# A change to a kernel

A Trainium2 kernel in raw Bass. Each change is traced through the code before it is run; then its result is given, and at the end why.

## The inputs

The reference program's inputs, by name, type and shape:

~~~text
x: float32 [12500, 32]
src: int32 [400000]
dst: int32 [400000]
edge_attr_3: float32 [400000, 3]
edge_attr_32: float32 [400000, 32]
edge_attr_4: float32 [400000, 4]
edge_attr_5: float32 [400000, 5]
edge_attr_8: float32 [400000, 8]
edge_weight1: float32 [400000, 1]
L0_gnn_W1: float32 [32, 64]
L0_gnn_b1: float32 [64]
L0_gnn_W2: float32 [64, 256]
L0_gnn_b2: float32 [256]
L0_gnn_si_w0: float32 [8, 8]
L0_gnn_si_w1: float32 [8, 8]
L1_gnn_W: float32 [6, 8, 8]
L2_gnn_W1: float32 [32, 64]
L2_gnn_b1: float32 [64]
L2_gnn_W2: float32 [64, 32]
L2_gnn_b2: float32 [32]
L3_gnn_W1: float32 [8, 64]
L3_gnn_b1: float32 [64]
L3_gnn_W2: float32 [64, 64]
L3_gnn_b2: float32 [64]
L3_gnn_W3: float32 [64, 256]
L3_gnn_b3: float32 [256]
L3_gnn_Ws: float32 [8, 8]
L3_gnn_Wv: float32 [8, 8]
~~~

## The kernel

This version passes the check below. Parts that the changes do not touch are left out, as marked.

~~~python
from contextlib import ExitStack
import concourse.bass as bass
import numpy as np
from concourse import mybir
F32 = mybir.dt.float32
I32 = mybir.dt.int32
U32 = mybir.dt.uint32
ALU = mybir.AluOpType
ACT = mybir.ActivationFunctionType
AX = mybir.AxisListType.X
DVE_ONLY = [mybir.EngineType.DVE]
NODES, EDGES, FEAT, MUL = 12500, 400000, 32, 8
P = 128
TILES = 5
BLOCK = TILES * P
SLOTS = 4
REAL_BLOCKS = EDGES // BLOCK
TURNS = -(-REAL_BLOCKS // SLOTS)
BLOCKS = TURNS * SLOTS
WINDOW = 64
ACC = NODES + WINDOW
HID = 64
WPATHS = 4 * MUL * MUL
HARM = 9
OUTER = 4 * FEAT + 5 * 3 * MUL
OCH = 125
NT = 125
GROUP = 4
GN = NT * GROUP
# ... lines 30 to 35 stand in the diff
    a = a.reshape((BLOCKS, TILES, P) + a.shape[1:])
    a = np.moveaxis(a, 1, 2)
    return np.ascontiguousarray(np.concatenate([a, a[:SLOTS]]))
def edge_major(a):
    a = np.concatenate([a, np.zeros((BLOCKS * BLOCK - EDGES, a.shape[1]), a.dtype)])
    a = np.moveaxis(a.reshape(BLOCKS, BLOCK, -1), 1, 2)
    return np.ascontiguousarray(np.concatenate([a, a[:SLOTS]]))
def path_columns(w, order):
    w = w.reshape(-1, 4, MUL, MUL)
    vv_s, ss_s, s_v, v_v = (w[:, p] for p in order)
    scalars = np.stack([vv_s, ss_s], 1)
    return np.ascontiguousarray(np.concatenate([
# ... lines 48 to 53 stand in the diff
    for c in range(3):
        m[MUL + c::3, MUL + c::3] = w1
    return m
def coupling(l1, l2, l3):
    from math import factorial as f, sqrt
    def su2(j1, m1, j2, m2, j3, m3):
# ... lines 60 to 87 left out
def coupling_layout(w):
# ... lines 89 to 91 left out
    for path, (le, ln, lo) in enumerate(cg):
        c = cg[le, ln, lo]
        for a in range(2 * le + 1):
            for m in range(2 * ln + 1):
                for k in range(2 * lo + 1):
                    for i in range(MUL):
                        feat = i if ln == 0 else MUL + 3 * i + m
# ... lines 99 to 110 left out
        sb = lambda name, shape, dt=F32: ctx.enter_context(nc.sbuf_tensor(name, shape, dt))
# ... lines 112 to 117 left out
            "acc": sb("acc", [P, 2, ACC]),
            "local": sb("local", [P, BLOCKS, TILES]),
            "iota0": sb("iota0", [P, WINDOW]),
            "lo": sb("lo", [1, BLOCKS]),
            "passes": sb("passes", [1, 1], I32),
            "ident": sb("ident", [P, P]),
# ... lines 124 to 139 left out
def setup(nc, a, k, lo_row, span_row):
    with ExitStack() as ctx:
        sb = lambda name, shape, dt=F32: ctx.enter_context(nc.sbuf_tensor(name, shape, dt))
        sem = lambda name: ctx.enter_context(nc.semaphore(name))
# ... lines 144 to 157 left out
        with nc.Block() as block:
            @block.sync
            def _(sp):
# ... lines 161 to 169 left out
                sp.dma_start(k["lo"][:, :], lo_row).then_inc(lo_loaded, 16)
                sp.dma_start(lo_all[:, :], lo_row.broadcast_to([P, BLOCKS])).then_inc(lo_loaded, 16)
                sp.dma_start(spans[:, :], span_row).then_inc(spans_loaded, 16)
            @block.gpsimd
            def _(pool):
                pool.memset(k["ident"][:, :], 0.0).then_inc(made, 1)
                pool.wait_ge(made, 1)
                pool.affine_select(out=k["ident"][:, :], in_=k["ident"][:, :], compare_op=ALU.not_equal, fill=1.0,
                                   base=0, pattern=[[-1, P]], channel_multiplier=1).then_inc(made, 1)
# ... lines 179 to 182 left out
            def _(dve):
# ... lines 184 to 188 left out
                dve.tensor_reduce(lowest[:, :], by_block_f[:, :, :], AX, ALU.min).then_inc(found, 1)
                dve.tensor_reduce(highest[:, :], by_block_f[:, :, :], AX, ALU.max).then_inc(found, 1)
# ... lines 191 to 193 left out
                dve.tensor_reduce(span_max[:, :], span[:, :], AX, ALU.max).then_inc(found, 1)
# ... lines 195 to 203 left out
                dve.tensor_reduce(widest[:, :], spans[:, :], AX, ALU.max).then_inc(found, 1)
                dve.wait_ge(found, 10)
                dve.tensor_copy(k["passes"][:, :], widest[:, :]).then_inc(found, 1)
                dve.wait_ge(found, 11)
def hold(engine, sem, value, passed):
    engine.wait_ge(sem, value)
    engine.sem_inc(passed, 1)
class Turns:
    def __init__(self, engine, k):
        self.engine = engine
        self.passes = engine.value_load(k["passes"][0:1, 0:1], min_val=0, max_val=NODES) // WINDOW + 1
    def flat(self):
        return self.engine.Fori(0, self.passes * TURNS, 1)
def load_blocks(sp, k, loads, used, loaded, ended):
    def fill(slot, block):
        for dst, src in loads:
            sp.dma_start(dst[slot], src(block)).then_inc(loaded[slot], 16)
    turns = Turns(sp, k)
    for s in range(SLOTS):
        fill(s, 0 * SLOTS + s)
    with sp.Fori(0, turns.passes, 1) as p:
        with sp.Fori(0, TURNS, 1) as i:
            for s in range(SLOTS):
                sp.wait_ge(used, (p * TURNS + i) * SLOTS + s + 1)
# ... lines 228 to 230 left out
def gather_rows(pool, k, table, idx, rows, loaded, per_load, gathered, started):
    turns = Turns(pool, k)
    with turns.flat() as g:
        for s in range(SLOTS):
            hold(pool, loaded[s], (g + 1) * per_load, started)
            for t in range(TILES):
                pool.indirect_dma_start(rows[s][:, t, :], None, table,
                                        bass.IndirectOffsetOnAxis(ap=idx[s][:, t:t + 1].bitcast(U32), axis=0))\
                    .then_inc(gathered[s], 16)
class Windows:
    def __init__(self, dve, k, iota, base_f, base, stepped, parts):
# ... lines 242 to 260 stand in the diff
            self.k["local"][:, bass.ds(block, 1), :].rearrange("p b t -> p (b t)")[:, :, None]
            .broadcast_to([P, TILES, WINDOW]), ALU.is_equal)
def nc_values(nc, row):
# ... lines 264 to 288 stand in the diff
        loaded, gathered = [sem(f"loaded{s}") for s in range(SLOTS)], [sem(f"gathered{s}") for s in range(SLOTS)]
# ... lines 290 to 308 stand in the diff
                load_blocks(sp, k, [
                    ([x[:, :] for x in idx], lambda b: one(a["src_blocks"], b)),
                    ([x[:, :, :].rearrange("p t c -> p (t c)") for x in sh],
                     lambda b: one(a["sh4"], b, "b p t c -> p (b t c)")),
                    ([x[:, :] for x in feat], lambda b: one(a[feats], b)),
                ], msg_ready, loaded, ended)
            @block.gpsimd
            def _(pool):
# ... lines 317 to 336 stand in the diff
                            pe.wait_ge(hidden_ready, (b + 1) * PER_BLOCK)
                            if not (isinstance(b, int) and b == 0):
                                pe.wait_ge(w_used, b - 1)
                        mm = pe.matmul(banks[bank][:, t * WPATHS:(t + 1) * WPATHS],
                                       hidden[slot][:, t * P:(t + 1) * P], w_out[:, :], start=True, stop=True)
                        if t == TILES - 1:
# ... lines 343 to 387 stand in the diff
                block_act(1, 1)
                with turns.flat() as g:
                    for s in range(SLOTS):
                        block_act(g * SLOTS + s + 2, (s + 2) % SLOTS)
# ... lines 392 to 411 stand in the diff
                            harm = h[:, :, 1:4][:, :, None, :].broadcast_to([P, TILES, MUL, 3])
                            vecs = x[:, :, MUL:].rearrange("p t (i m) -> p t i m", m=3)
                            win.one_hot(onehot[s], i * SLOTS + s).then_inc(vec, 1)
                            dve.wait_ge(gathered[s], g * (16 * TILES) + 16 * TILES)
                            dve.wait_ge(loaded[s], g * 48 + 48)
                            dve.tensor_tensor(vsh[:, :, :, :], vecs, harm, ALU.mult).then_inc(vec, 1)
                            dve.tensor_tensor(scaled[:, :, MUL:], x[:, :, :],
                                              h[:, :, 0:1].broadcast_to([P, TILES, FEAT]), ALU.mult).then_inc(vec, 1)
                            dve.wait_ge(vec, n * VEC + 2)
                            dve.tensor_reduce(scaled[:, :, 0:MUL], vsh[:, :, :, :], AX, ALU.add).then_inc(vec, 1)
                            dve.wait_ge(w_ready, n + 1)
                            w = banks[s % 2][:, 0:TILES * WPATHS].rearrange("p (t n) -> p t n", t=TILES)
# ... lines 424 to 453 stand in the diff
def coupled_edges(nc, a, k, table):
    with ExitStack() as ctx:
        sb = lambda n, shape, dt=F32: ctx.enter_context(nc.sbuf_tensor(f"coupled_{n}", shape, dt))
        sem = lambda n: ctx.enter_context(nc.semaphore(f"coupled_{n}"))
        ring = lambda n, shape, dt=F32: [sb(f"{n}{s}", shape, dt) for s in range(SLOTS)]
# ... lines 459 to 465 stand in the diff
        started, ended = sem("started"), sem("ended")
        with nc.Block() as block:
            @block.sync
            def _(sp):
                load_blocks(sp, k, [
                    ([x[:, :] for x in idx], lambda b: one(a["src_blocks"], b)),
# ... lines 472 to 475 left out
            def _(pool):
                gather_rows(pool, k, table, idx, rows, loaded, 32, gathered, started)
            @block.tensor
            def _(pe):
                turns = Turns(pe, k)
                pe.wait_ge(ones, 2 * SLOTS)
                with turns.flat() as g:
                    for s in range(SLOTS):
                        n = g * SLOTS + s
                        if s == 0:
                            pe.wait_ge(summed, n)
                        else:
                            pe.wait_ge(summed, n - 1)
                        pe.wait_ge(msg_ready, n + 1)
                        for c in range(2):
                            for t in range(TILES):
                                mm = pe.matmul(win_ps[s % 2][0:OCH, c * WINDOW:(c + 1) * WINDOW],
                                               prod[s][:, t, c * OCH:(c + 1) * OCH], onehot[s][:, t, :],
                                               start=(t == 0), stop=(t == TILES - 1))
                        mm.then_inc(spread, 1)
            @block.vector
            def _(dve):
                for s in range(SLOTS):
                    dve.memset(prod[s][:, :, OUTER:OUTER + 1], 1.0).then_inc(ones, 1)
                    dve.memset(prod[s][:, :, OUTER + 1:], 0.0).then_inc(ones, 1)
                win = Windows(dve, k, iota, base_f, base, stepped, (P, 2))
                turns = Turns(dve, k)
                def add_window(n, s, at):
                    dve.wait_ge(summed, n)
                    dve.wait_ge(spread, n + 1)
                    dst = k["acc"][0:OCH, :, bass.ds(at, WINDOW)]
                    dve.tensor_tensor(dst, dst, win_ps[s % 2][0:OCH, 0:2 * WINDOW].rearrange("p (c w) -> p c w", c=2),
                                      ALU.add).then_inc(summed, 1)
# ... lines 509 to 515 stand in the diff
                            win.one_hot(onehot[s], i * SLOTS + s)
                            dve.wait_ge(gathered[s], g * (16 * TILES) + 16 * TILES)
                            dve.wait_ge(loaded[s], g * 32 + 32)
                            dve.tensor_tensor(
                                prod[s][:, :, 0:4 * FEAT].rearrange("p t (c f) -> p t c f", c=4),
                                h[:, :, 0:4][:, :, :, None].broadcast_to([P, TILES, 4, FEAT]),
                                x[:, :, None, :].broadcast_to([P, TILES, 4, FEAT]), ALU.mult)
                            dve.tensor_tensor(
# ... lines 524 to 526 left out
                                .then_inc(msg_ready, 1)
                            if s > 0:
                                add_window(n - 1, s - 1, bases[s - 1])
                        add_window(g * SLOTS + (SLOTS - 1), SLOTS - 1, bases[SLOTS - 1])
                    win.next_window(p)
def conv_edges(nc, a, k, name, table):
    with ExitStack() as ctx:
        sb = lambda n, shape, dt=F32: ctx.enter_context(nc.sbuf_tensor(f"{name}_{n}", shape, dt))
        sem = lambda n: ctx.enter_context(nc.semaphore(f"{name}_{n}"))
# ... lines 536 to 542 stand in the diff
        started, ended = sem("started"), sem("ended")
        with nc.Block() as block:
            @block.sync
            def _(sp):
                load_blocks(sp, k, [([x[:, :] for x in idx], lambda b: one(a["src_blocks"], b))],
                            spread, loaded, ended)
            @block.gpsimd
            def _(pool):
                gather_rows(pool, k, table, idx, rows, loaded, 16, gathered, started)
            @block.tensor
            def _(pe):
                turns = Turns(pe, k)
                with turns.flat() as g:
                    for s in range(SLOTS):
                        n = g * SLOTS + s
                        if s == 0:
                            pe.wait_ge(summed, n)
                        else:
                            pe.wait_ge(summed, n - 1)
                        pe.wait_ge(msg_ready, n + 1)
                        pe.wait_ge(gathered[s], g * (16 * TILES) + 16 * TILES)
                        for t in range(TILES):
                            mm = pe.matmul(win_ps[s % 2][0:FEAT, 0:WINDOW], rows[s][:, t, :], onehot[s][:, t, :],
                                           start=(t == 0), stop=(t == TILES - 1))
                        mm.then_inc(spread, 1)
            @block.vector
            def _(dve):
                win = Windows(dve, k, iota, base_f, base, stepped, (FEAT, 1))
                turns = Turns(dve, k)
                def add_window(n, s, at):
                    dve.wait_ge(summed, n)
                    dve.wait_ge(spread, n + 1)
                    dst = k["acc"][0:FEAT, 0, bass.ds(at, WINDOW)]
                    dve.tensor_tensor(dst, dst, win_ps[s % 2][0:FEAT, 0:WINDOW], ALU.add).then_inc(summed, 1)
# ... lines 577 to 583 stand in the diff
                            if s > 0:
                                add_window(n - 1, s - 1, bases[s - 1])
                        add_window(g * SLOTS + (SLOTS - 1), SLOTS - 1, bases[SLOTS - 1])
                    win.next_window(p)
def node_rows(t, g):
    return t.rearrange("(g q p) f -> g p q f", q=GROUP, p=NT)[bass.ds(g, 1)].rearrange("g p q f -> p (g q) f")
class Steps:
    def __init__(self, dve, done, per_group, g, before=0):
        self.dve, self.done, self.base, self.n = dve, done, g * per_group + before, 0
# ... lines 593 to 596 left out
    def wait(self, n):
        self.dve.wait_ge(self.done, self.base + n)
NORM_DVE = 9
def normalise(nc, step, dve, b, root_ready, g):
    wide = [NT, GROUP, FEAT]
    over = lambda t: t[:, :, None].broadcast_to(wide)
    step.wait(step(dve.tensor_reduce(b["mean"][:, :], b["y"][:, :, :], AX, ALU.add)))
    step.wait(step(dve.tensor_scalar(b["mean"][:, :], b["mean"][:, :], 1.0 / FEAT, None, ALU.mult)))
    step.wait(step(dve.tensor_tensor(b["y"][:, :, :], b["y"][:, :, :], over(b["mean"]), ALU.subtract)))
    step.wait(step(dve.tensor_tensor(b["sq"][:, :, :], b["y"][:, :, :], b["y"][:, :, :], ALU.mult)))
    n = step(dve.tensor_reduce(b["var"][:, :], b["sq"][:, :, :], AX, ALU.add))
    dve.wait_ge(root_ready, g + 1)
    step.wait(step(dve.reciprocal(b["rstd"][:, :], b["root"][:, :])))
# ... lines 610 to 614 left out
def node_phase(nc, name):
    ctx = ExitStack()
    sb = lambda n, shape, dt=F32: ctx.enter_context(nc.sbuf_tensor(f"{name}_{n}", shape, dt))
    sem = lambda n: ctx.enter_context(nc.semaphore(f"{name}_{n}"))
    psum = lambda n, shape: ctx.enter_context(nc.psum_tensor(f"{name}_{n}_ps", shape, F32))
    return ctx, sb, sem, psum
def weighted_nodes(nc, a, k, name, x_in, x_out, self_w, agg_scale, self_scale):
# ... lines 622 to 628 stand in the diff
        own_loaded, x_loaded, xt_ready, mixed, own_ready = (sem(n) for n in ("own_loaded", "x_loaded", "xt_ready", "mixed", "own_ready"))
        copied, done, root_ready, stored = sem("copied"), sem("done"), sem("root_ready"), sem("stored")
        STEPS = 8
        with nc.Block() as block:
# ... lines 633 to 638 stand in the diff
                    sp.dma_start(node_rows(x_out, g), b["xn"][:, :, :]).then_inc(stored, 16)
                    sp.wait_ge(stored, g * 16 + 16)
                    sp.dma_start(x[:, :, :], node_rows(x_in, next_group(g))).then_inc(x_loaded, 16)
                sp.wait_ge(x_loaded, 16 * (GROUPS + 1))
                sp.wait_ge(stored, 16 * GROUPS)
            @block.tensor
# ... lines 645 to 669 stand in the diff
                    nc.scalar.activation(b["root"][:, :], b["var"][:, :], ACT.Sqrt, scale=1.0 / FEAT,
# ... lines 671 to 677 stand in the diff
                    dve.wait_ge(mixed, g + 1)
                    dve.wait_ge(stored, g * 16)
                    step.wait(step(dve.tensor_tensor(
                        b["y"][:, :, :], y_ps[:, 0:GROUP * FEAT].rearrange("p (q f) -> p q f", q=GROUP),
                        x[:, :, :], ALU.add)))
                    normalise(nc, step, dve, b, root_ready, g)
def next_group(g):
    return (g + 1) % GROUPS
def coupled_nodes(nc, a, k, x_in, x_out, u_out):
    ctx, sb, sem, psum = node_phase(nc, "coupled_nodes")
    with ctx:
        x, sums = sb("x", [NT, GROUP, FEAT]), sb("sums", [OCH, 2, GN])
# ... lines 690 to 692 left out
        y_ps = psum("y", [NT, 512])
        mix_loaded, mix_ready, x_loaded, mixed = sem("mix_loaded"), sem("mix_ready"), sem("x_loaded"), sem("mixed")
        copied, done, root_ready, stored, rootd_ready = sem("copied"), sem("done"), sem("root_ready"), sem("stored"), sem("rootd_ready")
        STEPS = 11
        with nc.Block() as block:
            @block.sync
            def _(sp):
# ... lines 700 to 711 left out
            def _(pe):
                pe.wait_ge(mix_ready, 1)
                with pe.Fori(0, GROUPS, 1) as g:
                    pe.wait_ge(copied, g * 2 + 2)
                    pe.wait_ge(done, g * STEPS)
                    for q in range(GROUP):
                        for c in range(2):
                            mm = pe.matmul(y_ps[:, q * (FEAT + 1):(q + 1) * (FEAT + 1)], sums[:, c, q * NT:(q + 1) * NT],
                                           mix[:, c, :], start=(c == 0), stop=(c == 1))
                    mm.then_inc(mixed, 1)
            @block.scalar
            def _(act):
                with act.Fori(0, GROUPS, 1) as g:
                    act.wait_ge(mixed, g)
                    for c in range(2):
                        nc.scalar.activation(sums[:, c, :], k["acc"][0:OCH, c, bass.ds(g * GN, GN)], ACT.Copy)\
                          .then_inc(copied, 1)
# ... lines 729 to 731 left out
                    nc.scalar.activation(b["root"][:, :], b["var"][:, :], ACT.Sqrt, scale=1.0 / FEAT,
                                         bias=k["eps"][0:NT, 0:1]).then_inc(root_ready, 1)
            @block.vector
            def _(dve):
                dve.wait_ge(mix_loaded, 32)
                dve.tensor_tensor(mix[:, :, :], mix[:, :, :], coef[:, :, :], ALU.mult).then_inc(mix_ready, 1)
                with dve.Fori(0, GROUPS, 1) as g:
                    step = Steps(dve, done, STEPS, g)
# ... lines 740 to 744 left out
                    step.wait(step(dve.tensor_scalar(deg[:, :], y[:, :, FEAT], 1.0, None, ALU.add)))
# ... lines 746 to 748 left out
                    step.wait(step(dve.reciprocal(dinv, root_d[:, :])))
                    step(dve.tensor_tensor(u[:, :, :], b["xn"][:, :, :],
                                           dinv[:, :, None].broadcast_to([NT, GROUP, FEAT]), ALU.mult))
def conv1_nodes(nc, a, k, u_in, u_out):
    ctx, sb, sem, psum = node_phase(nc, "conv1_nodes")
    with ctx:
        u, sums = sb("u", [NT, GROUP, FEAT]), sb("sums", [FEAT, GN])
# ... lines 756 to 758 left out
        params, u_loaded, copied, turned, done, stored = (sem(n) for n in ("params", "u_loaded", "copied", "turned", "done", "stored"))
        STEPS, TURNED, COPIED = 3, 4, 3
        with nc.Block() as block:
# ... lines 762 to 805 left out
            def _(dve):
                with dve.Fori(0, GROUPS, 1) as g:
# ... lines 808 to 813 left out
                    step.wait(step(dve.tensor_tensor(z[:, :, :], as_rows(agg_ps), u[:, :, :], ALU.add)))
# ... lines 815 to 818 left out
def conv2_nodes(nc, a, k, u_in, x_in, x_out):
    ctx, sb, sem, psum = node_phase(nc, "conv2_nodes")
    with ctx:
        u, x, sums = sb("u", [NT, GROUP, FEAT]), sb("x", [NT, GROUP, FEAT]), sb("sums", [FEAT, GN])
        z, bias = sb("z", [NT, GROUP, FEAT]), sb("bias", [NT, FEAT])
        b = norm_buffers(sb)
        agg_ps = psum("agg", [NT, 512])
        params, loaded, copied, turned, done, root_ready, stored = (
            sem(n) for n in ("params", "loaded", "copied", "turned", "done", "root_ready", "stored"))
        STEPS = 12
        with nc.Block() as block:
            @block.sync
            def _(sp):
                sp.dma_start(bias[:, :], a["L2_gnn_b2"].rearrange("(o n) -> o n", o=1).broadcast_to([NT, FEAT]))\
                  .then_inc(params, 16)
# ... lines 834 to 844 left out
            def _(pe):
                pe.wait_ge(params, 16)
                with pe.Fori(0, GROUPS, 1) as g:
                    pe.wait_ge(done, g * STEPS)
                    pe.wait_ge(copied, g + 1)
                    for q in range(GROUP):
                        mm = pe.matmul(agg_ps[:, q * FEAT:(q + 1) * FEAT], sums[:, q * NT:(q + 1) * NT],
                                       k["ident"][0:FEAT, 0:FEAT], start=True, stop=True)
                    mm.then_inc(turned, 1)
            @block.scalar
            def _(act):
                with act.Fori(0, GROUPS, 1) as g:
                    act.wait_ge(turned, g)
                    nc.scalar.activation(sums[:, :], k["acc"][0:FEAT, 0, bass.ds(g * GN, GN)], ACT.Copy).then_inc(copied, 1)
                    act.wait_ge(done, g * STEPS + 10)
                    nc.scalar.activation(b["root"][:, :], b["var"][:, :], ACT.Sqrt, scale=1.0 / FEAT,
                                         bias=k["eps"][0:NT, 0:1]).then_inc(root_ready, 1)
            @block.vector
            def _(dve):
                dve.wait_ge(params, 16)
                with dve.Fori(0, GROUPS, 1) as g:
                    step = Steps(dve, done, STEPS, g)
# ... lines 867 to 871 left out
                    step.wait(step(dve.tensor_tensor(
                        z[:, :, :], agg_ps[:, 0:GROUP * FEAT].rearrange("p (q f) -> p q f", q=GROUP), u[:, :, :], ALU.add)))
                    step.wait(step(dve.tensor_tensor(z[:, :, :], z[:, :, :], dinv, ALU.mult)))
                    step.wait(step(dve.tensor_tensor(z[:, :, :], z[:, :, :], bias[:, None, :].broadcast_to(wide), ALU.add)))
                    step.wait(step(dve.tensor_scalar(z[:, :, :], z[:, :, :], 0.0, None, ALU.max)))
                    step.wait(step(dve.tensor_tensor(b["y"][:, :, :], z[:, :, :], x[:, :, :], ALU.add)))
                    normalise(nc, step, dve, b, root_ready, g)
def kernel(**inputs):
    import concourse.bacc as bacc
    from concourse.bass_utils import run_bass_kernel_spmd
    v = {n: np.asarray(x) for n, x in inputs.items()}
    coef, mix = coupling_layout(v["L1_gnn_W"])
    dst = np.concatenate([v["dst"], np.full(BLOCKS * BLOCK - EDGES, -1, v["dst"].dtype)])
    arrays = {
        "x": v["x"], "dst": v["dst"],
        "dst_lanes": np.ascontiguousarray(dst.reshape(BLOCKS * TILES, P).T),
# ... lines 888 to 896 stand in the diff
        "L3_gnn_W3": path_columns(v["L3_gnn_W3"], (1, 0, 2, 3)),
        "L3_gnn_b3": path_columns(v["L3_gnn_b3"][None], (1, 0, 2, 3))[0],
    }
    for n in ("L0_gnn_W1", "L0_gnn_b1", "L2_gnn_W1", "L2_gnn_b1", "L2_gnn_W2", "L2_gnn_b2",
              "L3_gnn_W1", "L3_gnn_b1", "L3_gnn_W2", "L3_gnn_b2"):
# ... lines 902 to 909 left out
~~~

## The check

Each version is built for the chip and then run in the instruction-level simulator with its race detector on. The run must end, and the outputs must be finite and agree with the reference within bounds. A version can fail by a data race, a semaphore race, a deadlock, NaN or inf, wrong values, a read of memory that it has not written, or a refusal by the build. The simulator fills memory that was never written with NaN and refuses most reads of bytes that still belong to an earlier tile.

## Change 1, to the kernel above

~~~diff
--- before.py
+++ after.py
@@ -30,6 +30,8 @@
 GROUPS = NODES // GN
 EPS = 1e-5
 HALF = BLOCK // 2
+TO_S, V_V = 2 * MUL * MUL, 3 * MUL * MUL // 2
+WCH = (TO_S + V_V + 3 * MUL) // 2
 LO_SPLIT = REAL_BLOCKS // 125
 def edge_order(a, fill=0):
     a = np.concatenate([a, np.full((BLOCKS * BLOCK - EDGES,) + a.shape[1:], fill, a.dtype)])
@@ -48,6 +50,16 @@
         scalars.transpose(0, 3, 1, 2).reshape(len(w), 2 * MUL * MUL),
         s_v.transpose(0, 2, 1).reshape(len(w), MUL * MUL),
         v_v.transpose(0, 2, 1).reshape(len(w), MUL * MUL)], 1))
+def half_rows(blocks):
+    b, n, _ = blocks.shape
+    return np.ascontiguousarray(blocks.reshape(b, n, 2, HALF).transpose(0, 2, 1, 3)).reshape(b, 2 * n, HALF)
+def message_sums():
+    m = np.zeros((2 * WCH, FEAT), np.float32)
+    vector = np.arange(3 * MUL).reshape(MUL, 3) + MUL
+    m[np.arange(TO_S), np.repeat(np.arange(MUL), 2 * MUL)] = 1
+    m[TO_S + np.arange(V_V), np.repeat(vector.T.reshape(-1), MUL // 2)] = 1
+    m[TO_S + V_V + np.arange(3 * MUL), vector.reshape(-1)] = 1
+    return m.reshape(2, WCH, FEAT)
 def irrep_blocks(w0, w1):
     m = np.zeros((FEAT, FEAT), w0.dtype)
     m[:MUL, :MUL] = w0
@@ -242,19 +254,22 @@
         self.dve, self.k, self.iota, self.base_f, self.base, self.stepped = dve, k, iota, base_f, base, stepped
         dve.memset(k["acc"][0:parts[0], 0:parts[1], :], 0.0).then_inc(stepped, 1)
         dve.tensor_copy(iota[:, :], k["iota0"][:, :]).then_inc(stepped, 1)
-        dve.tensor_copy(base_f[:, :], k["lo"][:, :]).then_inc(stepped, 1)
-        dve.tensor_copy(base[:, :, :].rearrange("o i s -> o (i s)"), k["lo"][:, :]).then_inc(stepped, 1)
+        dve.memset(base_f[:, :], float(NODES)).then_inc(stepped, 1)
+        dve.wait_ge(stepped, 3)
+        dve.tensor_copy(base_f[:, 1:BLOCKS + 1], k["lo"][:, :]).then_inc(stepped, 1)
         dve.wait_ge(stepped, 4)
+        dve.tensor_copy(base[:, :], base_f[:, :]).then_inc(stepped, 1)
+        dve.wait_ge(stepped, 5)
     def next_window(self, p):
         dve = self.dve
         dve.tensor_scalar(self.iota[:, :], self.iota[:, :], float(WINDOW), None, ALU.add).then_inc(self.stepped, 1)
         dve.tensor_scalar(self.base_f[:, :], self.base_f[:, :], float(WINDOW), float(NODES), ALU.add, ALU.min)\
            .then_inc(self.stepped, 1)
-        dve.wait_ge(self.stepped, p * 3 + 6)
-        dve.tensor_copy(self.base[:, :, :].rearrange("o i s -> o (i s)"), self.base_f[:, :]).then_inc(self.stepped, 1)
         dve.wait_ge(self.stepped, p * 3 + 7)
-    def bases(self, i):
-        return nc_values(self.k["nc"], self.base[0:1, bass.ds(i, 1), :].rearrange("o i s -> o (i s)"))
+        dve.tensor_copy(self.base[:, :], self.base_f[:, :]).then_inc(self.stepped, 1)
+        dve.wait_ge(self.stepped, p * 3 + 8)
+    def bases(self, block, count=SLOTS):
+        return nc_values(self.k["nc"], self.base[0:1, bass.ds(block + 1, count)])
     def one_hot(self, dst, block):
         return self.dve.tensor_tensor(
             dst[:, :, :], self.iota[:, None, :].broadcast_to([P, TILES, WINDOW]),
@@ -264,25 +279,25 @@
     return nc.values_load_multi_w_load_instructions(row, engines=DVE_ONLY, min_val=0, max_val=NODES)[1]
 def weighted_edges(nc, a, k, name, table, feats, fan_in, weights, biases, func):
     deep = len(weights) == 3
-    layers = len(weights) - 1
+    halves = 2 if deep else 1
+    fan_rows = halves * fan_in
     with ExitStack() as ctx:
         sb = lambda n, shape, dt=F32: ctx.enter_context(nc.sbuf_tensor(f"{name}_{n}", shape, dt))
         sem = lambda n: ctx.enter_context(nc.semaphore(f"{name}_{n}"))
         ring = lambda n, shape, dt=F32: [sb(f"{n}{s}", shape, dt) for s in range(SLOTS)]
         psum = lambda n, shape: ctx.enter_context(nc.psum_tensor(f"{name}_{n}_ps", shape, F32))
-        idx, feat, sh = ring("idx", [P, TILES], I32), ring("feat", [fan_in, BLOCK]), ring("sh", [P, TILES, 4])
-        rows, onehot, msg = ring("rows", [P, TILES, FEAT]), ring("onehot", [P, TILES, WINDOW]), ring("msg", [P, TILES, FEAT])
-        hidden = ring("hidden", [HID + 1, BLOCK])
-        first = sb("first", [HID, HALF])
-        w_in, w_mid, w_out = sb("w_in", [fan_in, HID]), sb("w_mid", [HID, HID]), sb("w_out", [HID + 1, WPATHS])
-        b_in, b_mid = sb("b_in", [HID, 1]), sb("b_mid", [HID, 1])
-        iota, base_f, base = sb("iota", [P, WINDOW]), sb("base_f", [1, BLOCKS]), sb("base", [1, TURNS, SLOTS], I32)
+        idx, feat, sh = ring("idx", [P, TILES], I32), ring("feat", [fan_rows, BLOCK // halves]), ring("sh", [P, TILES, 4])
+        rows, onehot, prod = ring("rows", [P, TILES, FEAT]), ring("onehot", [P, TILES, WINDOW]), ring("prod", [P, TILES, 2 * WCH])
+        hidden = ring("hidden", [P, BLOCK])
+        first = sb("first", [P, HALF])
+        w_in, w_mid, w_out = sb("w_in", [fan_rows, halves * HID]), sb("w_mid", [P, 2, HID]), sb("w_out", [P, WPATHS])
+        b_in, b_mid = sb("b_in", [halves * HID, 1]), sb("b_mid", [HID, 1])
+        iota, base_f, base = sb("iota", [P, WINDOW]), sb("base_f", [1, BLOCKS + SLOTS]), sb("base", [1, BLOCKS + SLOTS], I32)
         vsh = sb("vsh", [P, TILES, MUL, 3])
         scaled = sb("scaled", [P, TILES, MUL + FEAT])
-        to_s = sb("to_s", [P, TILES, MUL, 2 * MUL])
-        to_v = sb("to_v", [P, TILES, 4 * MUL, MUL])
-        sums = sb("sums", [P, TILES, 4 * MUL])
-        s_sh = sb("s_sh", [P, TILES, MUL, 3])
+        s_v = sb("s_v", [P, TILES, MUL, MUL])
+        v_v = sb("v_v", [P, TILES, 3 * MUL, MUL])
+        sums = sb("sums", [P, TILES, MUL])
         banks = [psum("weights0", [P, 3 * 512]), psum("weights1", [P, 3 * 512])]
         hid_ps = psum("hid", [P, 512])
         win_ps = psum("win", [P, 512])
@@ -290,19 +305,24 @@
         params, ones = sem("params"), sem("ones")
         pre_ready, hidden_ready = sem("pre_ready"), sem("hidden_ready")
         w_ready, w_used = sem("w_ready"), sem("w_used")
-        vec, crossed, summed, msg_ready = sem("vec"), sem("crossed"), sem("summed"), sem("msg_ready")
+        vec, summed, msg_ready = sem("vec"), sem("summed"), sem("msg_ready")
         spread, stepped = sem("spread"), sem("stepped")
-        started, ended, held = sem("started"), sem("ended"), sem("held")
-        PARAMS = 16 * 2 * len(weights)
-        PER_BLOCK = 2 * layers
+        started, ended, held, zeroed = sem("started"), sem("ended"), sem("held"), sem("zeroed")
+        PARAMS = 16 * (4 if not deep else 9)
+        PER_BLOCK = 3 if deep else 2
         VEC = 6
+        ZEROED = SLOTS + 3
         with nc.Block() as block:
             @block.sync
             def _(sp):
-                sp.dma_start(w_in[:, :], a[weights[0]]).then_inc(params, 16)
-                sp.dma_start(b_in[:, :], a[biases[0]].rearrange("(h o) -> h o", o=1)).then_inc(params, 16)
+                sp.wait_ge(ones, ZEROED)
+                for h in range(halves):
+                    sp.dma_start(w_in[h * fan_in:(h + 1) * fan_in, h * HID:(h + 1) * HID], a[weights[0]]).then_inc(params, 16)
+                    sp.dma_start(b_in[h * HID:(h + 1) * HID, :], a[biases[0]].rearrange("(h o) -> h o", o=1))\
+                      .then_inc(params, 16)
                 if deep:
-                    sp.dma_start(w_mid[:, :], a[weights[1]]).then_inc(params, 16)
+                    for h in range(2):
+                        sp.dma_start(w_mid[h * HID:(h + 1) * HID, h, :], a[weights[1]]).then_inc(params, 16)
                     sp.dma_start(b_mid[:, :], a[biases[1]].rearrange("(h o) -> h o", o=1)).then_inc(params, 16)
                 sp.dma_start(w_out[0:HID, :], a[weights[-1]]).then_inc(params, 16)
                 sp.dma_start(w_out[HID:HID + 1, :], a[biases[-1]].rearrange("(o n) -> o n", o=1)).then_inc(params, 16)
@@ -317,20 +337,17 @@
                 gather_rows(pool, k, table, idx, rows, loaded, 48, gathered, started)
             @block.tensor
             def _(pe):
-                def hidden_mm(b, slot, half, layer):
-                    n = b * PER_BLOCK + layers * half + layer
-                    cols = slice(half * HALF, half * HALF + HALF)
-                    if layer == 0:
-                        if isinstance(n, int) and n == 0:
-                            pe.wait_ge(params, PARAMS)
-                        else:
-                            pe.wait_ge(hidden_ready, n + 1 - layers)
-                        pe.matmul(hid_ps[0:HID, 0:HALF], w_in[:, :], feat[slot][:, cols], start=True, stop=True)\
-                          .then_inc(pre_ready, 1)
+                def hidden_mm(b, slot, u):
+                    if isinstance(b, int) and b * PER_BLOCK + u == 0:
+                        pe.wait_ge(params, PARAMS)
                     else:
-                        hold(pe, hidden_ready, n, held)
-                        pe.matmul(hid_ps[HID:2 * HID, 0:HALF], w_mid[:, :], first[:, :], start=True, stop=True)\
-                          .then_inc(pre_ready, 1)
+                        hold(pe, hidden_ready, b * PER_BLOCK + u, held)
+                    if deep and u > 0:
+                        mm = pe.matmul(hid_ps[0:HID, 0:HALF], w_mid[:, u - 1, :], first[:, :], start=True, stop=True)
+                    else:
+                        mm = pe.matmul(hid_ps[0:halves * HID, 0:HALF], w_in[:, :], feat[slot][:, u * HALF:(u + 1) * HALF],
+                                       start=True, stop=True)
+                    mm.then_inc(pre_ready, 1)
                 def weight_mm(b, slot, bank, tiles):
                     for t in tiles:
                         if t == 0:
@@ -343,45 +360,46 @@
                             mm.then_inc(w_ready, 1)
                 def both(b_h, slot_h, turn_h, b_w, slot_w, bank_w):
                     pe.wait_ge(loaded[slot_h], turn_h * 48 + 48)
-                    hidden_mm(b_h, slot_h, 0, 0)
+                    hidden_mm(b_h, slot_h, 0)
                     weight_mm(b_w, slot_w, bank_w, [0, 1])
-                    if deep:
-                        hidden_mm(b_h, slot_h, 0, 1)
-                    hidden_mm(b_h, slot_h, 1, 0)
+                    hidden_mm(b_h, slot_h, 1)
                     weight_mm(b_w, slot_w, bank_w, [2, 3])
                     if deep:
-                        hidden_mm(b_h, slot_h, 1, 1)
+                        hidden_mm(b_h, slot_h, 2)
                     weight_mm(b_w, slot_w, bank_w, [4])
                 turns = Turns(pe, k)
-                pe.wait_ge(ones, SLOTS + 1)
+                pe.wait_ge(ones, ZEROED + SLOTS + 1)
                 pe.wait_ge(loaded[0], 48)
-                for half in range(2):
-                    for layer in range(layers):
-                        hidden_mm(0, 0, half, layer)
+                for u in range(PER_BLOCK):
+                    hidden_mm(0, 0, u)
                 both(1, 1, 0, 0, 0, 0)
-                with turns.flat() as g:
-                    for s in range(SLOTS):
-                        n = g * SLOTS + s
-                        both(n + 2, (s + 2) % SLOTS, g + (s + 2) // SLOTS, n + 1, (s + 1) % SLOTS, (s + 1) % 2)
-                        pe.wait_ge(summed, n)
-                        pe.wait_ge(msg_ready, n + 1)
-                        for t in range(TILES):
-                            mm = pe.matmul(win_ps[0:FEAT, 0:WINDOW], msg[s][:, t, :], onehot[s][:, t, :],
-                                           start=(t == 0), stop=(t == TILES - 1))
-                        mm.then_inc(spread, 1)
+                with pe.Fori(0, turns.passes, 1) as p:
+                    with pe.Fori(0, TURNS, 1) as i:
+                        g = p * TURNS + i
+                        for s in range(SLOTS):
+                            n = g * SLOTS + s
+                            both(n + 2, (s + 2) % SLOTS, g + (s + 2) // SLOTS, n + 1, (s + 1) % SLOTS, (s + 1) % 2)
+                            pe.wait_ge(summed, n + p + 1)
+                            pe.wait_ge(msg_ready, n + 1)
+                            for c in range(2):
+                                for t in range(TILES):
+                                    mm = pe.matmul(win_ps[0:WCH, c * WINDOW:(c + 1) * WINDOW],
+                                                   prod[s][:, t, c * WCH:(c + 1) * WCH], onehot[s][:, t, :],
+                                                   start=(t == 0), stop=(t == TILES - 1))
+                            mm.then_inc(spread, 1)
             @block.scalar
             def _(act):
-                def hidden_act(b, slot, half, layer):
-                    n = b * PER_BLOCK + layers * half + layer
-                    last = layer == layers - 1
-                    act.wait_ge(pre_ready, n + 1)
-                    dst = hidden[slot][0:HID, half * HALF:half * HALF + HALF] if last else first[:, :]
-                    nc.scalar.activation(dst, hid_ps[HID * layer:HID * layer + HID, 0:HALF], func,
-                                         bias=(b_mid if layer else b_in)[:, 0:1]).then_inc(hidden_ready, 1)
                 def block_act(b, slot):
-                    for half in range(2):
-                        for layer in range(layers):
-                            hidden_act(b, slot, half, layer)
+                    for u in range(PER_BLOCK):
+                        act.wait_ge(pre_ready, b * PER_BLOCK + u + 1)
+                        if deep and u == 0:
+                            step = nc.scalar.activation(first[:, :], hid_ps[:, 0:HALF], func, bias=b_in[:, 0:1])
+                        else:
+                            half = u - 1 if deep else u
+                            step = nc.scalar.activation(
+                                hidden[slot][0:HID, half * HALF:(half + 1) * HALF], hid_ps[0:HID, 0:HALF], func,
+                                bias=(b_mid if deep else b_in)[:, 0:1])
+                        step.then_inc(hidden_ready, 1)
                 turns = Turns(act, k)
                 act.wait_ge(params, PARAMS)
                 block_act(0, 0)
@@ -392,20 +410,29 @@
             @block.vector
             def _(dve):
                 for s in range(SLOTS):
+                    dve.memset(hidden[s][HID:, :], 0.0).then_inc(ones, 1)
+                dve.memset(w_out[HID:, :], 0.0).then_inc(ones, 1)
+                dve.memset(w_in[:, :], 0.0).then_inc(ones, 1)
+                dve.memset(w_mid[:, :, :], 0.0).then_inc(ones, 1)
+                dve.wait_ge(ones, ZEROED)
+                for s in range(SLOTS):
                     dve.memset(hidden[s][HID:HID + 1, :], 1.0).then_inc(ones, 1)
                 dve.wait_ge(params, PARAMS)
-                dots = w_out[:, 0:2 * MUL * MUL].rearrange("h (o q i) -> h o q i", q=2, i=MUL)[:, :, 0, :]
+                dots = w_out[0:HID + 1, 0:2 * MUL * MUL].rearrange("h (o q i) -> h o q i", q=2, i=MUL)[:, :, 0, :]
                 dve.tensor_scalar(dots, dots, float(1 / np.sqrt(3.0)), None, ALU.mult).then_inc(ones, 1)
-                win = Windows(dve, k, iota, base_f, base, stepped, (FEAT, 1))
+                win = Windows(dve, k, iota, base_f, base, stepped, (WCH, 2))
+                dve.memset(win_ps[0:WCH, 0:2 * WINDOW], 0.0).then_inc(zeroed, 1)
+                dve.wait_ge(zeroed, 1)
                 turns = Turns(dve, k)
-                def add_window(n, at):
-                    dve.wait_ge(spread, n + 1)
-                    dst = k["acc"][0:FEAT, 0, bass.ds(at, WINDOW)]
-                    dve.tensor_tensor(dst, dst, win_ps[0:FEAT, 0:WINDOW], ALU.add).then_inc(summed, 1)
+                def add_window(count, at):
+                    dve.wait_ge(summed, count)
+                    dst = k["acc"][0:WCH, :, bass.ds(at, WINDOW)]
+                    dve.tensor_tensor(dst, dst, win_ps[0:WCH, 0:2 * WINDOW].rearrange("p (c w) -> p c w", c=2),
+                                      ALU.add).then_inc(summed, 1)
                 with dve.Fori(0, turns.passes, 1) as p:
                     with dve.Fori(0, TURNS, 1) as i:
                         g = p * TURNS + i
-                        bases = win.bases(i)
+                        before = win.bases(i * SLOTS - 1)
                         for s in range(SLOTS):
                             n = g * SLOTS + s
                             x, h = rows[s], sh[s]
@@ -424,30 +451,32 @@
                             w_s = w[:, :, 0:2 * MUL * MUL].rearrange("p t (o i) -> p t o i", o=MUL)
                             w_sv = w[:, :, 2 * MUL * MUL:3 * MUL * MUL].rearrange("p t (o i) -> p t o i", o=MUL)
                             w_vv = w[:, :, 3 * MUL * MUL:].rearrange("p t (o i) -> p t o i", o=MUL)
-                            dve.tensor_tensor(to_v[:, :, 0:MUL, :], w_sv,
+                            dve.tensor_tensor(s_v[:, :, :, :], w_sv,
                                               x[:, :, None, 0:MUL].broadcast_to([P, TILES, MUL, MUL]), ALU.mult)
                             dve.wait_ge(vec, n * VEC + 4)
                             for m in range(3):
                                 v_m = scaled[:, :, 2 * MUL:].rearrange("p t (i m) -> p t m i", m=3)[:, :, m]
                                 last = dve.tensor_tensor(
-                                    to_v[:, :, MUL:, :].rearrange("p t (o m) i -> p t m o i", m=3)[:, :, m],
-                                    w_vv, v_m[:, :, None, :].broadcast_to([P, TILES, MUL, MUL]), ALU.mult)
+                                    v_v[:, :, m * MUL:(m + 1) * MUL, :], w_vv,
+                                    v_m[:, :, None, :].broadcast_to([P, TILES, MUL, MUL]), ALU.mult)
                             last.then_inc(vec, 1)
-                            dve.tensor_tensor(to_s[:, :, :, :], w_s,
+                            dve.tensor_tensor(prod[s][:, :, 0:TO_S].rearrange("p t (o i) -> p t o i", o=MUL), w_s,
                                               scaled[:, :, None, 0:2 * MUL].broadcast_to([P, TILES, MUL, 2 * MUL]),
                                               ALU.mult).then_inc(w_used, 1)
-                            if s > 0:
-                                add_window(n - 1, bases[s - 1])
-                            dve.wait_ge(w_used, n + 1)
-                            dve.tensor_reduce(sums[:, :, :], to_v[:, :, :, :], AX, ALU.add).then_inc(vec, 1)
-                            dve.tensor_reduce(msg[s][:, :, 0:MUL], to_s[:, :, :, :], AX, ALU.add)
+                            dve.wait_ge(spread, n)
+                            add_window(n + p, before[s])
+                            dve.wait_ge(vec, n * VEC + 5)
+                            dve.tensor_reduce(sums[:, :, :], s_v[:, :, :, :], AX, ALU.add).then_inc(vec, 1)
+                            dve.tensor_tensor(
+                                prod[s][:, :, TO_S:TO_S + V_V].rearrange("p t (o i) -> p t o i", i=MUL // 2),
+                                v_v[:, :, :, 0:MUL // 2], v_v[:, :, :, MUL // 2:], ALU.add)
                             dve.wait_ge(vec, n * VEC + 6)
-                            dve.tensor_tensor(s_sh[:, :, :, :], sums[:, :, 0:MUL][:, :, :, None]
-                                              .broadcast_to([P, TILES, MUL, 3]), harm, ALU.mult).then_inc(crossed, 1)
-                            dve.wait_ge(crossed, n + 1)
-                            dve.tensor_tensor(msg[s][:, :, MUL:], s_sh[:, :, :, :].rearrange("p t o m -> p t (o m)"),
-                                              sums[:, :, MUL:], ALU.add).then_inc(msg_ready, 1)
-                        add_window(g * SLOTS + (SLOTS - 1), bases[SLOTS - 1])
+                            dve.tensor_tensor(prod[s][:, :, TO_S + V_V:].rearrange("p t (o m) -> p t o m", m=3),
+                                              sums[:, :, :, None].broadcast_to([P, TILES, MUL, 3]), harm,
+                                              ALU.mult).then_inc(msg_ready, 1)
+                    last_base = win.bases(BLOCKS - 1, 1)[0]
+                    dve.wait_ge(spread, (p + 1) * BLOCKS)
+                    add_window((p + 1) * BLOCKS + p, last_base)
                     win.next_window(p)
 def one(src, b, to="b p t -> p (b t)"):
     return src[bass.ds(b, 1)].rearrange(to)
@@ -459,7 +488,7 @@
         idx, sh = ring("idx", [P, TILES], I32), ring("sh", [P, TILES, HARM])
         rows, onehot = ring("rows", [P, TILES, FEAT]), ring("onehot", [P, TILES, WINDOW])
         prod = ring("prod", [P, TILES, 2 * OCH])
-        iota, base_f, base = sb("iota", [P, WINDOW]), sb("base_f", [1, BLOCKS]), sb("base", [1, TURNS, SLOTS], I32)
+        iota, base_f, base = sb("iota", [P, WINDOW]), sb("base_f", [1, BLOCKS + SLOTS]), sb("base", [1, BLOCKS + SLOTS], I32)
         win_ps = [ctx.enter_context(nc.psum_tensor(f"coupled_win{b}", [P, 512], F32)) for b in range(2)]
         loaded, gathered = [sem(f"loaded{s}") for s in range(SLOTS)], [sem(f"gathered{s}") for s in range(SLOTS)]
         msg_ready, spread, summed, stepped, ones = sem("msg_ready"), sem("spread"), sem("summed"), sem("stepped"), sem("ones")
@@ -509,7 +538,7 @@
                 with dve.Fori(0, turns.passes, 1) as p:
                     with dve.Fori(0, TURNS, 1) as i:
                         g = p * TURNS + i
-                        bases = win.bases(i)
+                        bases = win.bases(i * SLOTS)
                         for s in range(SLOTS):
                             n = g * SLOTS + s
                             x, h = rows[s], sh[s]
@@ -536,7 +565,7 @@
         ring = lambda n, shape, dt=F32: [sb(f"{n}{s}", shape, dt) for s in range(SLOTS)]
         idx = ring("idx", [P, TILES], I32)
         rows, onehot = ring("rows", [P, TILES, FEAT]), ring("onehot", [P, TILES, WINDOW])
-        iota, base_f, base = sb("iota", [P, WINDOW]), sb("base_f", [1, BLOCKS]), sb("base", [1, TURNS, SLOTS], I32)
+        iota, base_f, base = sb("iota", [P, WINDOW]), sb("base_f", [1, BLOCKS + SLOTS]), sb("base", [1, BLOCKS + SLOTS], I32)
         win_ps = [ctx.enter_context(nc.psum_tensor(f"{name}_win{b}", [P, 512], F32)) for b in range(2)]
         loaded, gathered = [sem(f"loaded{s}") for s in range(SLOTS)], [sem(f"gathered{s}") for s in range(SLOTS)]
         msg_ready, spread, summed, stepped = sem("msg_ready"), sem("spread"), sem("summed"), sem("stepped")
@@ -577,7 +606,7 @@
                 with dve.Fori(0, turns.passes, 1) as p:
                     with dve.Fori(0, TURNS, 1) as i:
                         g = p * TURNS + i
-                        bases = win.bases(i)
+                        bases = win.bases(i * SLOTS)
                         for s in range(SLOTS):
                             n = g * SLOTS + s
                             win.one_hot(onehot[s], i * SLOTS + s).then_inc(msg_ready, 1)
@@ -622,7 +651,7 @@
     ctx, sb, sem, psum = node_phase(nc, f"{name}_nodes")
     with ctx:
         x, xt = sb("x", [NT, GROUP, FEAT]), sb("xt", [FEAT, GN])
-        sums = sb("sums", [FEAT, GN])
+        sums, ends = sb("sums", [WCH, 2, GN]), sb("ends", [WCH, 2, FEAT])
         own = sb("own", [FEAT, FEAT])
         b = norm_buffers(sb)
         xt_ps, y_ps = psum("xt", [FEAT, 512]), psum("y", [NT, 512])
@@ -633,6 +662,7 @@
             @block.sync
             def _(sp):
                 sp.dma_start(own[:, :], a[self_w]).then_inc(own_loaded, 16)
+                sp.dma_start(ends[:, :, :], a["sum_columns"].rearrange("c p f -> p c f")).then_inc(own_loaded, 16)
                 sp.dma_start(x[:, :, :], node_rows(x_in, 0)).then_inc(x_loaded, 16)
                 with sp.Fori(0, GROUPS, 1) as g:
                     sp.wait_ge(done, g * STEPS + STEPS)
@@ -645,25 +675,27 @@
             def _(pe):
                 with pe.Fori(0, GROUPS, 1) as g:
                     pe.wait_ge(x_loaded, g * 16 + 16)
-                    pe.wait_ge(copied, g * 2)
+                    pe.wait_ge(copied, g * 3)
                     for q in range(GROUP):
                         mm = pe.transpose(xt_ps[:, q * NT:(q + 1) * NT], x[:, q, :], k["ident"][0:NT, 0:NT])
                     mm.then_inc(xt_ready, 1)
-                    pe.wait_ge(copied, g * 2 + 2)
+                    pe.wait_ge(copied, g * 3 + 3)
                     pe.wait_ge(done, g * STEPS)
                     pe.wait_ge(own_ready, 1)
                     for q in range(GROUP):
                         cols = slice(q * NT, (q + 1) * NT)
-                        pe.matmul(y_ps[:, q * FEAT:(q + 1) * FEAT], sums[:, cols], k["ident"][0:FEAT, 0:FEAT],
-                                  start=True, stop=False)
+                        for c in range(2):
+                            pe.matmul(y_ps[:, q * FEAT:(q + 1) * FEAT], sums[:, c, cols], ends[:, c, :],
+                                      start=(c == 0), stop=False)
                         mm = pe.matmul(y_ps[:, q * FEAT:(q + 1) * FEAT], xt[:, cols], own[:, :], start=False, stop=True)
                     mm.then_inc(mixed, 1)
             @block.scalar
             def _(act):
                 with act.Fori(0, GROUPS, 1) as g:
                     act.wait_ge(mixed, g)
-                    nc.scalar.activation(sums[:, :], k["acc"][0:FEAT, 0, bass.ds(g * GN, GN)], ACT.Copy,
-                                         scale=float(agg_scale)).then_inc(copied, 1)
+                    for c in range(2):
+                        nc.scalar.activation(sums[:, c, :], k["acc"][0:WCH, c, bass.ds(g * GN, GN)], ACT.Copy,
+                                             scale=float(agg_scale)).then_inc(copied, 1)
                     act.wait_ge(xt_ready, g + 1)
                     nc.scalar.activation(xt[:, :], xt_ps[:, 0:GN], ACT.Copy).then_inc(copied, 1)
                     act.wait_ge(done, g * STEPS + 6)
@@ -671,7 +703,7 @@
                                          bias=k["eps"][0:NT, 0:1]).then_inc(root_ready, 1)
             @block.vector
             def _(dve):
-                dve.wait_ge(own_loaded, 16)
+                dve.wait_ge(own_loaded, 32)
                 dve.tensor_scalar(own[:, :], own[:, :], float(self_scale), None, ALU.mult).then_inc(own_ready, 1)
                 with dve.Fori(0, GROUPS, 1) as g:
                     step = Steps(dve, done, STEPS, g)
@@ -888,9 +920,10 @@
         "src_blocks": edge_order(v["src"]),
         "sh4": edge_order(v["edge_attr_4"]),
         "sh9": edge_order(np.concatenate([v["edge_weight1"], v["edge_attr_3"], v["edge_attr_5"]], 1)),
-        "ef32": edge_major(v["edge_attr_32"]), "ef8": edge_major(v["edge_attr_8"]),
+        "ef32": edge_major(v["edge_attr_32"]), "ef8": half_rows(edge_major(v["edge_attr_8"])),
         "L0_self": irrep_blocks(v["L0_gnn_si_w0"], v["L0_gnn_si_w1"]),
         "L3_self": irrep_blocks(v["L3_gnn_Ws"], v["L3_gnn_Wv"]),
+        "sum_columns": message_sums(),
         "L1_mix": mix, "L1_coef": coef,
         "L0_gnn_W2": path_columns(v["L0_gnn_W2"], (3, 0, 1, 2)),
         "L0_gnn_b2": path_columns(v["L0_gnn_b2"][None], (3, 0, 1, 2))[0],
~~~

### Trace

1. Hunks in order.
- Constants: `TO_S`=128, `V_V`=96, `WCH`=(128+96+24)/2=124.
- Host helpers `half_rows`, `message_sums`.
- `Windows`: `base_f`/`base` flat with 632 entries, shifted by one; `stepped` waits; `bases(block, count)`.
- `weighted_edges` buffers: `feat`, `prod`, `hidden`, `first`, `w_in`, `w_mid`, `w_out`, `s_v`, `v_v`, `sums`.
- Semaphores: `crossed` gone, `zeroed` new; `PARAMS`, `PER_BLOCK`, `ZEROED`=7; parameter DMAs.
- `hidden_mm`, `both`, PE loop nest, `win_ps` in two chunks.
- `block_act`.
- DVE memsets, `add_window`, message body.
- `base` shapes and `bases` calls in `coupled_edges`, `conv_edges`.
- `weighted_nodes`: `sums`, `ends`, `copied`, `own_loaded`.
- Host arrays `ef8`, `sum_columns`.

2. `stepped`. The acc memset, iota copy and `base_f` memset give 3 (wait 3), the `lo` copy 4, the int copy 5. Pass p starts at 5+3p; two ops reach `p*3+7`, the copy `p*3+8`. Both waits match.

3. `base` indices. Entry 0 and 629..631 hold NODES, 1..628 hold `lo`; the memset covers all 632. `bases(i*4)` reads 1..4 at i=0 and 625..628 at i=156: blocks 4i..4i+3. `bases(i*4-1)` reads 0..3, later 624..627, so `before[s]` belongs to block 4i+s-1. `last_base` reads 628, block 627. Entry 0 stays 12500 through the `min`; window 12500..12563 fits `ACC`=12564, and the node phase reads only below 12500.

4. `params` and `ones`. Shallow: w_in, b_in, two w_out = 4 DMAs. Deep: 2×2 + 2 + 1 + 2 = 9. Both equal `PARAMS`/16. Can a DMA meet a zeroing memset? `sp.wait_ge(ones, ZEROED)` precedes them, and `dve.wait_ge(ones, ZEROED)` keeps later increments out of the count of 7. That DVE wait also orders the 1.0 memset on row 64 after the 0.0 memset. Four memsets and the `dots` scale give 12 = `ZEROED + SLOTS + 1`, the PE's wait. DVE waits `params` only after releasing SP: no cycle.

5. First writers. `hidden[64:]`, `w_out[64:]`, `w_in`, `w_mid` are memset whole; `b_in` is loaded per half (128 rows deep, 64 shallow); `hidden[0:64]` comes from ACT. `weight_mm` now contracts 128 rows, rows 65..127 being 0×0. `prod` is written at 0:128, 128:224, 224:248, all 248 columns. `win_ps[0:124, 0:128]` gets an fp32 DVE memset and `wait_ge(zeroed, 1)` before the first add; the Trainium skill, "PSUM — Partial Sum Buffer", allows VectorE 4-byte writes there.

6. Hidden layers, deep. `half_rows` maps [b,8,640] to [b,16,320], row h*8+f. Block-diagonal `w_in` [16,128] yields half 0 on partitions 0..63 and half 1 on 64..127 of `first`. `w_mid[:, u-1, :]` is non-zero only on rows of half u-1, so u=1,2 fill `hidden` columns 0:320 and 320:640. Block 0: u=0 waits `params`; u=1 waits `hidden_ready`≥1, u=2 ≥2; block 1, u=0 ≥3. Each matmul into the `hid_ps` bank waits for the previous activation, each activation for `pre_ready`: strict alternation, no bank overlap. Is `first` overwritten while read? ACT rewrites it after `pre_ready`≥3b+4, raised by a matmul later than both readers; the Trainium skill, "TensorE: Matmul & The Clock Gate", states matmuls end in program order. Shallow: waits 2b+u, the former values, on `feat` [32,640]. `weight_mm` waits (b+1)·`PER_BLOCK`, reached by block b's last activation.

7. `summed`/`spread`. Each pass makes 629 adds. n=0: DVE waits `spread`≥0, `summed`≥0, adds zeros at 12500, `summed`=1; PE waits `summed`≥1 and `msg_ready`≥1, writes, `spread`=1. n=1: DVE waits `spread`≥1, adds block 0's window at `lo[0]`, `summed`=2; PE waits 2. n=627: add brings 628, PE waits 628, `spread`=628; the tail waits `spread`≥628, `summed`≥628, brings 629. Pass 1, n=628: `add_window(629)` adds the stale window at 12500, `summed`=630; PE waits 628+1+1=630. Every PE write of `win_ps` follows the add before it, and every add follows the spread. Consecutive adds on overlapping acc columns are ordered by `wait_ge(summed, count)`.

8. Deadlock? DVE block n needs `w_ready`≥n+1, issued in PE's `both` before spread n-1, which needs `w_used`≥n-1, already raised. The add in block n needs spread n-1, which needs only `msg_ready`≥n and the add of block n-1. The chain advances.

9. Accumulation flags. Chunk 0 runs t=0..4 to its end before chunk 1's `start` clears the bank's bits; data stays, as the PSUM page cited above says. Columns 0:128 lie in one bank. PSUM total remains 3+3+1+1 = 8 banks.

10. DVE body. `vec` per block: one_hot, vsh, scaled, reduce, `last`, `sums` reduce = 6 = `VEC`. Removed waits: `w_used` n+1 and `crossed`. The `s_v` reduce and `v_v` add now follow `wait_ge(vec, n*6+5)`, raised by `last`; `s_v` and m=0,1 carry no increment but precede `last` on a queue the PSUM page calls strict FIFO. `sums` is read after `n*6+6`. Overwrites in block n+1: `scaled` follows the `n*6+6` wait, whose increment comes after its readers; `s_v`, `v_v`, `sums` follow waits at +2, +4, +5 of the new block. `prod[s]` and `onehot[s]` were read by spread n-4; block n-1 waited `spread`≥n-1, also across the pass edge. `msg_ready` sits on the last op writing `prod` and reading `sh`. Each op has at most one PSUM input, and SBUF inputs start at partition 0.

11. Values. Row o*16+j goes to column o. `v_v` row m*8+o, folded to 4, goes to `vector.T` flat = 8+3o+m. The last 24 in (o m) order go to 8+3o+m. `reshape(2,124,32)` pairs `prod` column c*124+p with `ends[p,c]`. The sum equals the old `msg`.

12. `weighted_nodes`. ACT raises `copied` three times per group: waits 0 and 3 at g=0, 72 and 75 at g=24. `ends` is read after `own_ready`, which follows `own_loaded`≥32, both DMAs. Per q: start, add, add. acc rows 0:124 of both planes are zeroed by `(WCH, 2)`.

13. Space. acc 100512 B plus `local` 12560 B; `prod` adds 19840 B, `s_v`+`v_v` 5120 B, while `msg`, `to_s`, `to_v` leave. The total is far from about 208 KiB. The lines declaring DRAM inputs, which must pick up `sum_columns`, are left out. How many registers the new PE loop nest takes the Trainium skill does not say.

14. Weighing. No printed line yields a fault: counts agree, new reads have writers, layouts match. The riskiest new access is the lagged add from the single `win_ps` bank at n=0 and at pass edges; `wait_ge(zeroed, 1)`, `dve.wait_ge(spread, n)` and `pe.wait_ge(summed, n + p + 1)` close it. A residual risk lies in the build of the nested PE loop and the single-value load. The version is expected to pass.

Verdict before the run: it passes the check (chance of passing: 73 in 100).

### Result

The version passed the check.

## Why change 1 passed

A near version failed with a data race:

~~~text
PsumBankConflict: PSUM bank conflict (core 0): DVE WRITE(weighted3_win_ps) and the earlier PE WRITE(weighted3_win_ps) both use PSUM bank 7, partitions 0-31, and nothing orders them: the earlier instruction is PE instruction #24288 and engine DVE is only synchronized with PE instructions through #24270.
Prior Instruction I-3424 :  PE Matmult out=[dt.float32@weighted3_win_ps_set+128:[[512, 64], [1, 320]]] in=[dt.float32@weighted3_first_set:[[320, 128], [1, 320]], dt.float32@weighted3_w_mid_set+64:[[128, 128], [1, 64]]] start_tensor_calc=True stop_tensor_calc=True tile_size=(128, 64) tile_position=(0, 0)  update:S[weighted3_pre_ready]++1
[cut]
~~~

From that version to this one:

~~~diff
--- before.py
+++ after.py
@@ -302,5 +302,4 @@
         hid_ps = psum("hid", [P, 512])
         win_ps = psum("win", [P, 512])
-        mid_ps = win_ps[0:HID, 2 * WINDOW:2 * WINDOW + HALF]
         loaded, gathered = [sem(f"loaded{s}") for s in range(SLOTS)], [sem(f"gathered{s}") for s in range(SLOTS)]
         params, ones = sem("params"), sem("ones")
@@ -345,5 +344,5 @@
                         hold(pe, hidden_ready, b * PER_BLOCK + u, held)
                     if deep and u > 0:
-                        mm = pe.matmul(mid_ps, w_mid[:, u - 1, :], first[:, :], start=True, stop=True)
+                        mm = pe.matmul(hid_ps[0:HID, 0:HALF], w_mid[:, u - 1, :], first[:, :], start=True, stop=True)
                     else:
                         mm = pe.matmul(hid_ps[0:halves * HID, 0:HALF], w_in[:, :], feat[slot][:, u * HALF:(u + 1) * HALF],
@@ -399,6 +398,6 @@
                             half = u - 1 if deep else u
                             step = nc.scalar.activation(
-                                hidden[slot][0:HID, half * HALF:(half + 1) * HALF], mid_ps if deep else hid_ps[0:HID, 0:HALF],
-                                func, bias=(b_mid if deep else b_in)[:, 0:1])
+                                hidden[slot][0:HID, half * HALF:(half + 1) * HALF], hid_ps[0:HID, 0:HALF], func,
+                                bias=(b_mid if deep else b_in)[:, 0:1])
                         step.then_inc(hidden_ready, 1)
                 turns = Turns(act, k)
@@ -476,6 +475,7 @@
                                               sums[:, :, :, None].broadcast_to([P, TILES, MUL, 3]), harm,
                                               ALU.mult).then_inc(msg_ready, 1)
+                    last_base = win.bases(BLOCKS - 1, 1)[0]
                     dve.wait_ge(spread, (p + 1) * BLOCKS)
-                    add_window((p + 1) * BLOCKS + p, win.bases(BLOCKS - 1, 1)[0])
+                    add_window((p + 1) * BLOCKS + p, last_base)
                     win.next_window(p)
 def one(src, b, to="b p t -> p (b t)"):
~~~

The most fragile place is the `win_ps` bank, which TensorE and VectorE both use. The Trainium skill, "PSUM — Partial Sum Buffer", states the deciding rule: two engines on one bank and 32-partition quadrant must be ordered, even on disjoint columns.

The near version put `mid_ps = win_ps[0:HID, 2 * WINDOW:2 * WINDOW + HALF]` in that bank. The message matches: I-3424 writes `weighted3_win_ps` at +128, 64 partitions by 320 columns, from `first` and `w_mid` at +64, the u=2 matmul. The only VectorE write to `win_ps` is `dve.memset(win_ps[0:WCH, 0:2 * WINDOW], 0.0)`, so it is the DVE WRITE that the message names. No wait on `pre_ready` or `hidden_ready` precedes it, and the `hidden_mm` calls of the prologue and of the loop's first `both`, ahead of `pe.wait_ge(summed, n + p + 1)`, wait on neither `zeroed` nor `summed`. Columns 0:128 and 128:448 are disjoint; the bank is the same.

This version sends that matmul to `hid_ps[0:HID, 0:HALF]`, which only TensorE and ScalarE touch, alternating through `hold(pe, hidden_ready, b * PER_BLOCK + u, held)` and `act.wait_ge(pre_ready, b * PER_BLOCK + u + 1)`. The only TensorE writes left in `win_ps` are the spread matmuls. The first waits `summed`≥1, raised by the add that follows `dve.wait_ge(zeroed, 1)`; later ones are held by `pe.wait_ge(summed, n + p + 1)`, and the adds by `dve.wait_ge(spread, n)`, the last of each pass by `dve.wait_ge(spread, (p + 1) * BLOCKS)`. The chip is not run.

The trace in hindsight. Steps 6 and 7 decided it: step 6 showed TensorE and ScalarE alternating on `hid_ps`, step 7 the `summed`/`spread` chain on `win_ps` with 629 adds per pass, and step 5 placed the memset before the first add. Step 10 ordered `s_v` and the m=0,1 writes through queue order behind `last`; the race detector accepted that, which settles nothing about the chip. Step 13 rested on left-out lines for `sum_columns`, and step 7's pass edge is reached only if `widest`, whose input `span_row` is filled in lines not printed, gives more than one pass; a second pass is not shown to have run. The result settles the doubts on the nested PE loop and the single-value load: both built.

To carry over. When a change moves a matmul output or adds a VectorE memset in PSUM, list every engine that touches that bank and quadrant, prologue instructions included, and find a semaphore chain for each pair; disjoint columns of one bank do not separate them.
